# A change to a kernel

A Trainium2 kernel in Tile for eight cores. Each change is traced through the code before it is run; then its result is given, and at the end why.

## The inputs

From the reference program:

~~~python
kernel_name = 'mk_seq_preln_d1_jaxref_r4_bf00db'
~~~

The reference program's inputs, by name, type and shape, before any split over the cores:

~~~text
L0_attn_x: bfloat16 [1, 4096, 256]
L0_attn_rms_w: bfloat16 [256]
L0_attn_W_in: bfloat16 [256, 1024]
L0_attn_conv_w: bfloat16 [512, 1, 4]
L0_attn_conv_b: bfloat16 [512]
L0_attn_W_x: bfloat16 [512, 544]
L0_attn_W_dt: bfloat16 [512, 512]
L0_attn_A_log: bfloat16 [512, 16]
L0_attn_W_out: bfloat16 [512, 256]
L0_ffn_w1: bfloat16 [8, 256, 704]
L0_ffn_w3: bfloat16 [8, 256, 704]
L0_ffn_w2: bfloat16 [8, 704, 256]
~~~

## The kernel

This version passes the check below.

~~~python
import numpy as np
from contextlib import ExitStack
import concourse.tile as tile
from concourse import mybir, bass
from concourse.masks import make_identity
ALU = mybir.AluOpType
AF = mybir.ActivationFunctionType
BF = mybir.dt.bfloat16
F32 = mybir.dt.float32
G8 = [list(range(8))]
EPS = 1e-5
T = 512
H = 256
NS = 8
NCH = 8
def input_shard_spec():
    return {"L0_attn_A_log": (("core_a", "core_b"), "hbm")}
def kernel(tc, ins, outs):
    nc = tc.nc
    x_d = ins["L0_attn_x"]
    out = outs[0]
    tri = np.zeros((8, 8), np.float32)
    for r in range(8):
        tri[r, :r] = 1.0
    tri_d = nc.inline_tensor(tri, name="tri")
    with ExitStack() as st:
        const = st.enter_context(tc.tile_pool(name="const", bufs=1))
        work = st.enter_context(tc.tile_pool(name="work", bufs=2))
        dram = st.enter_context(tc.tile_pool(name="dram", bufs=1, space=bass.MemoryType.DRAM))
        ps_ = st.enter_context(tc.tile_pool(name="psum", bufs=1, space=bass.MemoryType.PSUM))
        big = st.enter_context(tc.tile_pool(name="big", bufs=2))
        sm = st.enter_context(tc.tile_pool(name="sm", bufs=2))
        def psum(tag, dtype=F32, shape=(128, T)):
            return ps_.tile(list(shape), dtype, name="ps_" + tag, tag=tag, bufs=2 if tag in ("A", "bx") else 1)
        fb = [big.tile([128, 4608], BF, name=f"fb{i}", tag="ffw", bufs=4) for i in range(4)]
        xb = big.tile([128, 2048], BF, name="xb", tag="wT")
        gb = [big.tile([128, 2048], BF, name=f"gb{i}", tag="G") for i in range(2)]
        dts = big.tile([128, 8, T], BF, name="dts", tag="ae", bufs=3)
        uTs = big.tile([128, 8, T], BF, name="uTs", tag="ae", bufs=3)
        def carve(buf, off, shape):
            v = buf[:, off:off + int(np.prod(shape))]
            pat = {1: "p a -> p a", 2: "p (a b) -> p a b", 3: "p (a b c) -> p a b c"}[len(shape)]
            return v.rearrange(pat, **dict(zip("abc"[:len(shape)], shape)))
        pid = nc.sync.partition_id()
        x_sb = carve(xb, 0, (4, 256))
        nc.sync.dma_start(out=x_sb.rearrange("i (pb par) d -> i pb (par d)", pb=2),
                          in_=x_d[0, bass.ds(pid * T, T), :].rearrange("(pb i par) d -> i pb (par d)", pb=2, par=2))
        xh_sb = carve(xb, 1024, (256,))
        nc.vector.memset(xh_sb, 0.0)
        nc.sync.dma_start(out=xh_sb[0:3, :], in_=x_d[0, bass.ds((pid + 7) % 8 * T + (T - 3), 3), :])
        def load(eng, t, src):
            eng.dma_start(out=t, in_=src)
            return t
        kp = "(k p) c -> p k c"
        wx = carve(fb[0], 0, (4, 544))
        wx_d = ins["L0_attn_W_x"][:, :].rearrange(kp, p=128)
        load(nc.scalar, wx[:, 0:2], wx_d[:, 0:2])
        alog = load(nc.scalar, const.tile([128, NS], BF, name="alog")[:], ins["L0_attn_A_log"][:, :])
        cw = load(nc.scalar, const.tile([128, 4, 4], BF, name="cw")[:], ins["L0_attn_conv_w"][:, :, :].rearrange("(b p) o k -> p b (o k)", p=128))
        load(nc.scalar, wx[:, 2:4], wx_d[:, 2:4])
        rmsw = load(nc.scalar, const.tile([128, 2], BF, name="rmsw")[:], ins["L0_attn_rms_w"][:].rearrange("(k p) -> p k", p=128))
        cb = load(nc.scalar, const.tile([128, 4], BF, name="cb")[:], ins["L0_attn_conv_b"][:].rearrange("(b p) -> p b", p=128))
        msk = const.tile([128, 8], F32, name="msk")
        nc.sync.dma_start(out=msk[:], in_=tri_d[bass.ds(pid, 1), :].rearrange("a b -> (a b)").partition_broadcast(128))
        wdt = load(nc.sync, carve(fb[0], 2176, (4, 512)), ins["L0_attn_W_dt"][:, :].rearrange(kp, p=128))
        win = load(nc.sync, carve(fb[1], 0, (2, 1024)), ins["L0_attn_W_in"][:, :].rearrange(kp, p=128))
        xF = const.tile([128, 4, 256], BF, name="xF")
        xv = x_d[0].rearrange("(m kk r t) d -> kk r t m d", m=4, kk=2, r=8)
        for kk in range(2):
            nc.sync.dma_start(out=xF[kk * 64:(kk + 1) * 64], in_=xv[kk, bass.ds(pid, 1)].rearrange("a t m d -> (a t) m d"))
        wo = load(nc.sync, const.tile([128, 4, 256], BF, name="wo")[:], ins["L0_attn_W_out"][:, :].rearrange(kp, p=128))
        ident = const.tile([128, 128], BF, name="ident")
        make_identity(nc, ident[:])
        def diag(o, src, n):
            nc.gpsimd.affine_select(o, src.unsqueeze(2).to_broadcast([128, n, 128]), [[0, n], [1, 128]],
                                    ALU.is_equal, 0.0, base=0, channel_multiplier=-1)
        ord_ = st.enter_context(ExitStack())
        ET = mybir.EngineType
        ord_.enter_context(tc.manual_schedule(engines={ET.Activation, ET.DVE, ET.PE, ET.Pool, ET.SP}))
        half = const.tile([128, 4], F32, name="half")
        nc.vector.memset(half[:], -0.5)
        zero = const.tile([128, T], BF, name="zero")
        nc.vector.memset(zero[:], 0.0)
        def keep_warm(n, tag="m"):
            ps = psum(tag)
            for _ in range(n):
                nc.tensor.matmul(ps[:], zero[:, 0:128], zero[:], start=True, stop=True)
        keep_warm(8)
        warm = const.tile([128, 1], F32, name="warm")
        nc.scalar.activation(warm[:], half[:, 0:1], AF.Exp)
        negA = const.tile([128, NS], F32, name="negA")
        nc.scalar.activation(negA[:], alog, AF.Exp)
        nc.scalar.activation(warm[:], half[:, 0:1], AF.Silu)
        def moments(mv, srcs):
            for b, src in enumerate(srcs):
                stt = work.tile([128, 6], F32, name="stt", tag="stt")
                nc.vector.bn_stats(stt[:], src)
                nc.vector.bn_aggr(mv[:, b, :], stt[:])
        def norm_scale(sc, var):
            nc.vector.tensor_scalar(sc, var, 1.0 + EPS, EPS * EPS, ALU.mult, ALU.add)
            nc.gpsimd.tensor_tensor(sc, sc, half[:, 0:sc.shape[1]], ALU.pow)
        wxT = carve(fb[2], 0, (4, T))
        Mx = carve(fb[3], 0, (4, T))
        for i in range(4):
            tp = psum("A" if i % 2 else "bx", BF)
            for k in range(4):
                nc.tensor.transpose(tp[:, k * 128:(k + 1) * 128], wx[:, k, i * 128:(i + 1) * 128], ident[:])
            nc.scalar.copy(wxT[:, i, :], tp[:])
        keep_warm(4)
        def mx(k, eng):
            ps = psum("g" if k % 2 else "o")
            for i in range(4):
                nc.tensor.matmul(ps[:], wxT[:, i, k * 128:(k + 1) * 128], wdt[:, i, :], start=(i == 0), stop=(i == 3))
            eng(Mx[:, k, :], ps[:])
        srcs = [x_sb[:, b, :] for b in range(4)] + [xh_sb]
        mv = const.tile([128, 5, 2], F32, name="mv")
        sc = const.tile([128, 5], F32, name="sc")
        moments(mv[:, 0:2], srcs[0:2])
        norm_scale(sc[:, 0:2], mv[:, 0:2, 1])
        moments(mv[:, 2:5], srcs[2:5])
        norm_scale(sc[:, 2:5], mv[:, 2:5, 1])
        xn = carve(fb[1], 2048, (5, 256))
        def xnorm(b):
            nc.vector.tensor_scalar(xn[:, b, :], srcs[b], mv[:, b, 0:1], sc[:, b:b + 1], ALU.subtract, ALU.mult)
        xnorm(0)
        xnorm(1)
        rwf = const.tile([128, 2], F32, name="rwf")
        nc.vector.tensor_copy(rwf[:], rmsw)
        cwf = const.tile([128, 4, 4], F32, name="cwf")
        nc.vector.tensor_copy(cwf[:], cw)
        cbf = const.tile([128, 4], F32, name="cbf")
        nc.vector.tensor_copy(cbf[:], cb)
        nc.vector.tensor_scalar(negA[:], negA[:], -1.0, None, ALU.mult)
        nc.vector.tensor_tensor(sc[:, 4:5], sc[:, 4:5], msk[:, 0:1], ALU.mult)
        xnorm(2)
        xnorm(3)
        xnorm(4)
        dcw = carve(fb[2], 2048, (12, 128))
        diag(dcw, cw[:, 0:3].rearrange("p b k -> p (b k)"), 12)
        mvF = const.tile([128, 4, 2], F32, name="mvF")
        scF = const.tile([128, 4], F32, name="scF")
        rsF = const.tile([128, 4], F32, name="rsF")
        diagA = const.tile([128, NS, 128], BF, name="diagA")
        diag(diagA[:], negA[:], NS)
        mx(0, nc.scalar.copy)
        mx(1, nc.scalar.copy)
        moments(mvF[:, 0:2], [xF[:, m, :] for m in range(2)])
        xnT = carve(fb[1], 3328, (2, 3 + T))
        xsp = carve(fb[3], 2048, (4, 3 + T))
        xsT = const.tile([128, 4, 2, H], BF, name="xsT")
        for k in range(2):
            tp = psum("m" if k else "y", BF, (128, T + 128))
            for b in range(5):
                nc.tensor.transpose(tp[:, b * 128:(b + 1) * 128], xn[:, b, k * 128:(k + 1) * 128], ident[:])
            o = xnT[:, k, 3:3 + T].rearrange("p (pb i par) -> p pb par i", pb=2, par=2)
            i = tp[:, 0:T].rearrange("p (pb par i) -> p pb par i", pb=2, par=2)
            if k:
                nc.scalar.mul(o, i, rwf[:, k:k + 1])
                nc.scalar.mul(xnT[:, k, 0:3], tp[:, T:T + 3], rwf[:, k:k + 1])
            else:
                nc.vector.tensor_scalar(o, i, rwf[:, k:k + 1], None, ALU.mult)
                nc.vector.tensor_scalar(xnT[:, k, 0:3], tp[:, T:T + 3], rwf[:, k:k + 1], None, ALU.mult)
        mx(2, nc.vector.tensor_copy)
        ph = psum("m", F32, (128, 4, 4))
        for c in range(4):
            for k in range(2):
                nc.tensor.matmul(ph[:, c, 0:3], win[:, k, c * 128:(c + 1) * 128], xnT[:, k, 0:3], start=(k == 0), stop=(k == 1))
        nc.vector.tensor_copy(xsp[:, :, 0:3], ph[:, :, 0:3])
        moments(mvF[:, 2:3], [xF[:, 2, :]])
        for c in (3, 0, 1, 2):
            ps = psum("bx" if c % 2 else "A")
            for k in range(2):
                nc.tensor.matmul(ps[:], win[:, k, c * 128:(c + 1) * 128], xnT[:, k, 3:3 + T], start=(k == 0), stop=(k == 1))
            if c in (3, 1):
                nc.vector.tensor_copy(xsp[:, c, 3:3 + T], ps[:])
            else:
                nc.scalar.copy(xsp[:, c, 3:3 + T], ps[:])
        mx(3, nc.scalar.copy)
        moments(mvF[:, 3:4], [xF[:, 3, :]])
        norm_scale(scF[:], mvF[:, :, 1])
        nc.vector.tensor_scalar(rsF[:], mvF[:, :, 1], EPS, None, ALU.add)
        nc.gpsimd.tensor_tensor(rsF[:], rsF[:], half[:, 0:4], ALU.pow)
        xnF = carve(gb[0], 0, (4, 256))
        xnFT = carve(gb[1], 0, (2, T))
        xln = const.tile([128, 4, 256], BF, name="xln")
        cv = carve(gb[0], 1024, (2, T))
        nc.vector.tensor_scalar(cv[:, 0, :], xsp[:, 3, 0:T], cwf[:, 3, 0:1], None, ALU.mult)
        for k in range(1, 4):
            nc.vector.tensor_scalar(cv[:, 1, :], xsp[:, 3, k:k + T], cwf[:, 3, k:k + 1], None, ALU.mult)
            nc.vector.tensor_tensor(cv[:, 0, :], cv[:, 0, :], cv[:, 1, :], ALU.add)
        def act_silu(c, src):
            nc.scalar.activation(xsT[:, c], src.rearrange("q (p two) -> q two p", two=2), AF.Silu, bias=cbf[:, c:c + 1])
        for m in range(4):
            nc.vector.tensor_scalar(xnF[:, m, :], xF[:, m, :], mvF[:, m, 0:1], scF[:, m:m + 1], ALU.subtract, ALU.mult)
        for c in range(3):
            ps = psum("A" if c % 2 else "bx")
            for k in range(4):
                nc.tensor.matmul(ps[:], dcw[:, c * 4 + k, :], xsp[:, c, k:k + T], start=(k == 0), stop=(k == 3))
            act_silu(c, ps[:])
            if c == 1:
                act_silu(3, cv[:, 0, :])
        BCs = const.tile([128, 8, 64], BF, name="BCs")
        BCr = const.tile([128, 8, 64], BF, name="BCr")
        dtr = const.tile([128, 8, 3, H], BF, name="dtr")
        uTr = const.tile([128, 8, 4, 128], BF, name="uTr")
        psb = psum("m", F32, (128, 4, 32))
        for b in range(4):
            for k in range(4):
                nc.tensor.matmul(psb[:, b, :], xsT[:, k, b % 2, b // 2 * 128:(b // 2 + 1) * 128], wx[:, k, 512:544], start=(k == 0), stop=(k == 3))
        for j in range(2):
            nc.vector.tensor_copy(BCs[:, j, :].rearrange("p (bc b n) -> p bc b n", bc=2, b=4),
                                  psb[:].rearrange("p b (bc j n) -> p j bc b n", bc=2, j=2)[:, j])
        nc.vector.tensor_copy(BCs[:, 2:8, :].rearrange("p (c j) f -> p c (j f)", c=3),
                              BCs[:, 0:2, :].rearrange("p j f -> p (j f)").unsqueeze(1).to_broadcast([128, 3, 128]))
        def dt(c):
            ps = psum("A" if c % 2 else "bx")
            for k in range(4):
                nc.tensor.matmul(ps[:], Mx[:, k, c * 128:(c + 1) * 128], xsT[:, k].rearrange("p a b -> p (a b)"), start=(k == 0), stop=(k == 3))
            nc.scalar.activation(dts[:, 2 * c, :], ps[:], AF.Softplus)
            nc.vector.tensor_copy(dts[:, 2 * c + 1, :], dts[:, 2 * c, :])
            u = us[c] = work.tile([128, 2, H], BF, name="u", tag="u")
            nc.vector.tensor_tensor(u[:].rearrange("p a b -> p (a b)"), dts[:, 2 * c, :], xsT[:, c].rearrange("p a b -> p (a b)"), ALU.mult)
        def u_t(c):
            tp = psum("y" if c % 2 else "m", BF, (128, 4, 128))
            for b in range(4):
                nc.tensor.transpose(tp[:, b, :], us[c][:, b % 2, b // 2 * 128:(b // 2 + 1) * 128], ident[:])
            nc.vector.tensor_copy(uTs[:, 2 * c, :], tp[:].rearrange("p b d -> p (b d)"))
            nc.vector.tensor_copy(uTs[:, 2 * c + 1, :], uTs[:, 2 * c, :])
        resT = const.tile([128, 4, T], BF, name="resT")
        def gate_t(k):
            tp = psum("o" if k else "g", BF)
            for m in range(4):
                nc.tensor.transpose(tp[:, m * 128:(m + 1) * 128], xnF[:, m, k * 128:(k + 1) * 128], ident[:])
            nc.vector.tensor_scalar(xnFT[:, k, :], tp[:], rwf[:, k:k + 1], None, ALU.mult)
        def gate(c):
            ps = psum("o" if c % 2 else "g")
            for k in range(2):
                nc.tensor.matmul(ps[:], win[:, k, 512 + c * 128:512 + (c + 1) * 128], xnFT[:, k, :], start=(k == 0), stop=(k == 1))
            nc.scalar.activation(resT[:, c, :], ps[:], AF.Silu)
        a2a = "R P S F -> S P R F"
        def exchange(o, i):
            with tc.collective(replica_groups=G8, shared_outs=[o], sems=1) as cc:
                inc = cc.remote_dma_broadcast_einops(o, i, remote_sem=cc.sems[0], rearrange=a2a)
                cc.wait_inc(cc.sems[0], inc, acquire=[o])
        us = {}
        exchange(BCr[:], BCs[:])
        for c in range(4):
            dt(c)
        for c in range(4):
            u_t(c)
        exchange(dtr[:, :, 0:2, :].rearrange("p s a h -> p s (a h)"), dts[:])
        exchange(uTr[:].rearrange("p s b d -> p s (b d)"), uTs[:])
        for k in range(2):
            gate_t(k)
        for c in range(4):
            gate(c)
        nc.scalar.activation(warm[:], half[:, 0:1], AF.Exp)
        Ct = const.tile([128, 2, 128], BF, name="Ct")
        ct = const.tile([128, 2, 128], BF, name="ct")
        nc.vector.tensor_copy(Ct[:].rearrange("p pb (s r) -> p pb s r", s=8),
                              BCr[:, :, 32:64].rearrange("p s (pb r) -> p pb s r", pb=2))
        tp = psum("m", BF, (128, 2, 128))
        for pb in range(2):
            nc.tensor.transpose(tp[:, pb, :], Ct[:, pb, :], ident[:])
        nc.vector.tensor_copy(ct[:], tp[:])
        scr = dram.tile([128, H], BF, name="scr")
        nc.sync.dma_start(out=scr[:], in_=ct[:].rearrange("p a b -> p (a b)"))
        BB = const.tile([128, 8, 34], BF, name="BB")
        cbe = const.tile([128, 8, 2, NS], F32, name="cbe")
        cbs = const.tile([128, 8, 2], F32, name="cbs")
        def blocks(o, par):
            return BCr[:, :, o:o + 32].rearrange("p s (pb par n) -> p s pb par n", pb=2, par=2)[:, :, :, par, :]
        nc.vector.tensor_copy(BB[:, :, 0:16].rearrange("p s (pb n) -> p s pb n", pb=2), blocks(0, 1))
        nc.vector.tensor_copy(BB[:, :, 16:32].rearrange("p s (pb n) -> p s pb n", pb=2), blocks(0, 0))
        nc.vector.tensor_tensor(cbe[:], blocks(0, 0), blocks(32, 0), ALU.mult)
        nc.vector.reduce_sum(cbs[:], cbe[:], axis=mybir.AxisListType.X)
        nc.vector.tensor_copy(BB[:, :, 32:34], cbs[:])
        cbcs, dBs, wTs, aes, Gs, bxs, hs, hps, ys_, ysns, yrs, w_, marks = ({} for _ in range(13))
        def load_c(s):
            t = cbcs[s] = big.tile([128, 2, NS, H], BF, name="cbc", tag="cbc")
            for par in range(2):
                nc.sync.dma_start(out=t[:, par].rearrange("p n t -> p (n t)"),
                                  in_=scr[s * 16 + par * 8:s * 16 + par * 8 + 8, :].rearrange("a t -> (a t)").partition_broadcast(128))
        def diag_b(s, part):
            if part == 0:
                dBs[s] = big.tile([128, 34, 128], BF, name="dB", tag="dB")
            a, b = ((0, 16), (16, 34))[part]
            diag(dBs[s][:, a:b], BB[:, s, a:b], b - a)
        load_c(0)
        load_c(1)
        diag_b(0, 0)
        diag_b(0, 1)
        for m in range(4):
            nc.vector.tensor_scalar(xln[:, m, :], xF[:, m, :], mvF[:, m, 0:1], rsF[:, m:m + 1], ALU.subtract, ALU.mult)
        def pair_dt(s):
            nc.vector.tensor_tensor(dtr[:, s, 2, :], dtr[:, s, 0, :], dtr[:, s, 1, :], ALU.add)
        def pair_cut(s):
            nc.vector.memset(dtr[:, s, 2, 0:1], 1e30)
        def odd_decay(s, g):
            if g == 0:
                wTs[s] = big.tile([128, 2, NS, 128], BF, name="wT", tag="wT")
            sl = slice(4 * g, 4 * g + 4)
            for pb in range(2):
                ps = psum("A")
                nc.tensor.matmul(ps[:], dtr[:, s, 1, pb * 128:(pb + 1) * 128], diagA[:, sl, :].rearrange("p a b -> p (a b)"), start=True, stop=True)
                nc.scalar.activation(wTs[s][:, pb, sl, :].rearrange("p a b -> p (a b)"), ps[:], AF.Exp)
        def odd_times_u(s, g):
            t = wTs[s][:, :, 4 * g:4 * g + 4, :]
            nc.vector.tensor_tensor(t, t, uTr[:, s, 0:4:2, :].unsqueeze(2).to_broadcast([128, 2, 4, 128]), ALU.mult)
        def decays(s, g):
            if g == 0:
                aes[s] = big.tile([128, 2, NS, H], BF, name="ae", tag="ae", bufs=3)
                Gs[s] = big.tile([128, NS, H], BF, name="G", tag="G")
            for n in range(4 * g, 4 * g + 4):
                nc.scalar.activation(aes[s][:, :, n, :], dtr[:, s, 0:3:2, :], AF.Exp, scale=negA[:, n:n + 1])
            sl = slice(4 * g, 4 * g + 4)
            nc.gpsimd.tensor_tensor(Gs[s][:, sl, :], aes[s][:, 0, sl, :], cbcs[s][:, 0, sl, :], ALU.mult)
        def bx(s, g):
            n0 = 2 * g
            t = bxs[s, g] = psum("bx", F32, (128, 2, H))
            for pb in range(2):
                nc.tensor.matmul(t[:, :, pb * 128:(pb + 1) * 128], uTr[:, s, pb * 2 + 1, :], dBs[s][:, pb * 8 + n0:pb * 8 + n0 + 2, :], start=(pb == 0), stop=False, skip_group_check=True)
            for pb in range(2):
                for j in range(2):
                    nc.tensor.matmul(t[:, j, pb * 128:(pb + 1) * 128], wTs[s][:, pb, n0 + j, :], dBs[s][:, 16 + pb * 8 + n0 + j, :], start=False, stop=(s == 0 and pb == 1 and j == 1), skip_group_check=True)
            if s:
                nc.tensor.matmul(t[:, :, 0], ident[:], a0h[s][:, n0:n0 + 2], start=False, stop=True, skip_group_check=True)
        a0h = {}
        a0 = const.tile([128, NCH, NS], F32, name="a0")
        dt0 = const.tile([128, NCH], F32, name="dt0")
        def first_decays():
            nc.vector.tensor_tensor(dt0[:], dtr[:, :, 0, 0], dtr[:, :, 1, 0], ALU.add)
            nc.vector.tensor_tensor(a0[:], dt0[:].unsqueeze(2).to_broadcast([128, NCH, NS]), negA[:].unsqueeze(1).to_broadcast([128, NCH, NS]), ALU.mult)
        def carry(s, gg):
            sl = slice(4 * gg, 4 * gg + 4)
            if gg == 0:
                a0h[s] = work.tile([128, NS], BF, name="a0h", tag="a0h")
            nc.vector.tensor_tensor(a0h[s][:, sl], a0[:, s, sl], hs[s - 1, gg][:, :, H - 1], ALU.mult)
        def scans(s, g):
            gg, n0 = g // 2, 2 * g
            if g % 2 == 0:
                hs[s, gg] = sm.tile([128, 4, H], BF, name="h", tag=f"h{gg}")
            h = hs[s, gg]
            k = g % 2 * 2
            marks[s, g] = nc.vector.tensor_tensor_scan(h[:, k:k + 2, :].rearrange("p n t -> p (n t)"), aes[s][:, 1, n0:n0 + 2, :].rearrange("p n t -> p (n t)"),
                                                   bxs[s, g][:].rearrange("p n t -> p (n t)"), 0.0, ALU.mult, ALU.add)
        def times_c(s, gg):
            sl = slice(4 * gg, 4 * gg + 4)
            hc = sm.tile([128, 4, H], BF, name="hc", tag="hc")
            gh = sm.tile([128, 4, H], BF, name="gh", tag="gh")
            h = hs[s, gg]
            nc.vector.tensor_tensor(hc[:], h[:], cbcs[s][:, 1, sl, :], ALU.mult)
            nc.vector.tensor_tensor(gh[:, :, 1:H], h[:, :, 0:H - 1], Gs[s][:, sl, 1:H], ALU.mult)
            if s:
                nc.vector.tensor_tensor(gh[:, :, 0], hs[s - 1, gg][:, :, H - 1], Gs[s][:, sl, 0], ALU.mult)
            else:
                nc.vector.memset(gh[:, :, 0:1], 0.0)
            hps[s, gg] = hc, gh
        def y_acc(s, gg):
            if gg == 0:
                y = ys_[s] = psum("y", F32, (128, 2, H))
                for pb in range(2):
                    nc.tensor.matmul(y[:, 0, pb * 128:(pb + 1) * 128], uTr[:, s, pb * 2, :], dBs[s][:, 32 + pb, :], start=(pb == 0), stop=False, skip_group_check=True)
            y = ys_[s]
            hc, gh = hps[s, gg]
            for par, o in ((1, hc), (0, gh)):
                for j in range(4):
                    nc.tensor.matmul(y[:, par, :], ident[:], o[:, j, :], start=False, stop=(gg == 1 and j == 3), skip_group_check=True)
        def y_out(s):
            ysns[s] = sm.tile([128, 8, 32, 2], BF, name="ysn", tag="ysn")
            nc.scalar.copy(ysns[s][:], ys_[s][:].rearrange("p par (r i) -> p r i par", r=8))
        def y_send(s):
            yr = yrs[s] = sm.tile([128, 8, 64], BF, name="yr", tag="yr", bufs=3)
            with tc.collective(replica_groups=G8, shared_outs=[yr[:]], sems=1) as cc:
                inc = cc.remote_dma_broadcast_einops(yr[:], ysns[s][:].rearrange("p r i a -> p r (i a)"), remote_sem=cc.sems[0], rearrange=a2a)
                cc.wait_inc(cc.sems[0], inc, acquire=[yr[:]])
        def load_ffn(e, after):
            t = big.tile([128, 4608], BF, name="ffw", tag="ffw", bufs=4)
            w1, w3, w2 = carve(t, 0, (2, 704)), carve(t, 1408, (2, 704)), carve(t, 2816, (6, 256))
            w_[e] = t, w2
            for o, i in ((w1, ins["L0_ffn_w1"][e].rearrange("(k p) f -> p k f", p=128)),
                         (w3, ins["L0_ffn_w3"][e].rearrange("(k p) f -> p k f", p=128)),
                         (w2[:, 0:5, :], ins["L0_ffn_w2"][e, 0:640, :].rearrange("(k p) f -> p k f", p=128)),
                         (w2[0:64, 5, :], ins["L0_ffn_w2"][e, 640:704, :])):
                d = nc.sync.dma_start(out=o, in_=i)
                tc.add_manual_dep(d.ins, after.ins.name, mybir.DependencyInfo(mybir.DependencyClass.Sync, mybir.DependencyReason.DATA), reason="behind the exchange")
        F = {"oo": psum("o", F32, (128, 2, 256))}
        def geo(u):
            m, kks = u
            return m, kks, 64 * len(kks), slice(kks[0] * 64, kks[-1] * 64 + 64)
        def ffn_in(u):
            m, kks, n, ts = geo(u)
            ys = sm.tile([128, 4, len(kks), 64], BF, name="ys", tag="ys", bufs=1)
            yz = sm.tile([128, 4, n], BF, name="yz", tag="yz", bufs=1)
            for i, kk in enumerate(kks):
                yv = yrs.pop(2 * m + kk)[:].rearrange("p (c j) t -> p j c t", j=2)
                nc.vector.tensor_tensor(ys[:, :, i, :], yv[:, 0], yv[:, 1], ALU.add)
            nc.vector.tensor_tensor(yz[:], ys[:].rearrange("p c k t -> p c (k t)"), resT[:, :, m * 128 + ts.start:m * 128 + ts.stop], ALU.mult)
            pso = F["o", u] = psum("bx", F32, (128, 256))[0:n] if m == 3 else F["oo"][:, m % 2, :]
            nc.tensor.matmul(pso, ident[:, ts], xF[:, m, :], start=True, stop=False, skip_group_check=True)
            nc.tensor.matmul(pso, ident[:, ts], xln[:, m, :], start=False, stop=False, skip_group_check=True)
            for c in range(4):
                nc.tensor.matmul(pso, yz[:, c, :], wo[:, c, :], start=False, stop=(c == 3), skip_group_check=True)
        def ffn_norm(u):
            m, kks, n, ts = geo(u)
            mv2 = F["mv", u] = work.tile([128, 1, 2], F32, name="mv2", tag="mv2")[0:n]
            rs2 = F["rs", u] = work.tile([128, 1], F32, name="rs2", tag="rs2")[0:n]
            stt = work.tile([128, 6], F32, name="stt2", tag="stt2")[0:n]
            nc.vector.bn_stats(stt, F["o", u])
            nc.vector.bn_aggr(mv2[:, 0, :], stt)
            nc.vector.tensor_scalar(rs2, mv2[:, :, 1], EPS, None, ALU.add)
            nc.gpsimd.tensor_tensor(rs2, rs2, half[0:n, 0:1], ALU.pow)
        def ffn_norm2(u):
            m, kks, n, ts = geo(u)
            nb = work.tile([128, 1], F32, name="nb", tag="nb")[0:n]
            nc.vector.tensor_scalar(nb, F["mv", u][:, 0, 0:1], F["rs", u], -1.0, ALU.mult, ALU.mult)
            xf = sm.tile([128, 256], BF, name="xf", tag="xf", bufs=1)[0:n]
            nc.scalar.activation(xf, F["o", u], AF.Identity, bias=nb, scale=F["rs", u])
            tp = psum("m", BF, (128, 2, n))
            for k in range(2):
                nc.tensor.transpose(tp[:, k, :], xf[:, k * 128:(k + 1) * 128], ident[0:n, 0:n])
            F["x", u] = sm.tile([128, 2, n], BF, name="xfT", tag="xfT", bufs=1)
            nc.scalar.copy(F["x", u][:], tp[:])
        def ffn_up(u, f0, f1, tags=("g", "m")):
            m, kks, n, ts = geo(u)
            x = F["x", u]
            gp, up = (psum(t, F32, (128, f1 - f0, n)) for t in tags)
            for i, ps in ((0, gp), (1, up)):
                for f in range(f0, f1):
                    for a, kk in enumerate(kks):
                        c = slice(a * 64, a * 64 + 64)
                        for k in range(2):
                            o = i * 1408 + k * 704 + f * 128
                            nc.tensor.matmul(ps[:, f - f0, c], w_[2 * m + kk][0][:, o:o + 128], x[:, k, c], start=(k == 0), stop=(k == 1))
            th = sm.tile([128, f1 - f0, n], F32, name="th", tag="th")
            nc.scalar.activation(th[:], gp[:], AF.Tanh, scale=0.5)
            F["u", u, f0] = gp, up, th
        def ffn_down(u, f0, f1):
            m, kks, n, ts = geo(u)
            gp, up, th = F["u", u, f0]
            sg = sm.tile([128, f1 - f0, n], BF, name="sg", tag="sg")
            hT = sm.tile([128, f1 - f0, n], BF, name="hT", tag="hT")
            nc.vector.scalar_tensor_tensor(sg[:], th[:], 1.0, gp[:], ALU.add, ALU.mult)
            nc.vector.scalar_tensor_tensor(hT[:], up[:], 0.5, sg[:], ALU.mult, ALU.mult)
            for f in range(f0, f1):
                kr = 64 if f == 5 else 128
                for a, kk in enumerate(kks):
                    c = slice(a * 64, a * 64 + 64)
                    nc.tensor.matmul(F["o", u][c, :], hT[0:kr, f - f0, c], w_[2 * m + kk][1][0:kr, f, :], start=False, stop=(f == 5), skip_group_check=True)
        def ffn_out(u):
            m, kks, n, ts = geo(u)
            osb = sm.tile([128, 256], BF, name="osb", tag="osb")[0:n]
            oall = sm.tile([128, 8, 256], BF, name="oall", tag="oall", bufs=1)[0:n]
            nc.scalar.copy(osb, F["o", u])
            with tc.collective(replica_groups=G8, shared_outs=[oall], sems=1, stream="out") as cc:
                inc = cc.remote_dma_broadcast_einops(oall, osb, remote_sem=cc.sems[0], repeat="R p f -> S p R f")
                cc.wait_inc(cc.sems[0], inc, acquire=[oall])
            for a, kk in enumerate(kks):
                t0 = (2 * m + kk) * T
                nc.sync.dma_start(out=out[0, t0:t0 + T, :].rearrange("(r t) d -> t r d", r=8), in_=oall[a * 64:(a + 1) * 64])
        pair = (0, 1)
        pair_dt(0)
        odd_decay(0, 0)
        first_decays()
        pair_cut(0)
        odd_times_u(0, 0)
        diag_b(1, 0)
        decays(0, 0)
        bx(0, 0)
        bx(0, 1)
        odd_decay(0, 1)
        pair_dt(1)
        decays(0, 1)
        nc.scalar.activation(a0[:], a0[:], AF.Exp)
        for g in range(2):
            odd_decay(1, g)
        for s in range(NCH):
            nx = s + 1 < NCH
            u_in = (s // 2 - 1, pair) if s >= 2 and s % 2 == 0 else None
            u_mid = (s // 2 - 1, pair) if s >= 3 and s % 2 == 1 else None
            if s:
                y_out(s - 1)
                y_send(s - 1)
            if s >= 4 and s % 2 == 0:
                ffn_out((s // 2 - 2, pair))
            if nx:
                diag_b(s + 1, 1)
            scans(s, 0)
            if s == 0:
                odd_times_u(0, 1)
            if nx:
                pair_cut(s + 1)
            bx(s, 2)
            if u_mid:
                ffn_norm(u_mid)
            if nx:
                decays(s + 1, 0)
            scans(s, 1)
            bx(s, 3)
            for e in {6: (5, 6), 7: (7,)}.get(s, (s - 1,) if s else ()):
                load_ffn(e, marks[s, 1])
            if nx:
                odd_times_u(s + 1, 0)
            if u_mid:
                ffn_norm2(u_mid)
            times_c(s, 0)
            if u_mid:
                ffn_up(u_mid, 0, 3)
            y_acc(s, 0)
            if nx:
                carry(s + 1, 0)
                decays(s + 1, 1)
            scans(s, 2)
            if nx:
                odd_times_u(s + 1, 1)
                if u_mid:
                    ffn_down(u_mid, 0, 3)
                    ffn_up(u_mid, 3, 6)
            elif u_mid:
                ffn_up(u_mid, 3, 6, ("A", "A"))
            scans(s, 3)
            if nx:
                bx(s + 1, 0)
                bx(s + 1, 1)
            if s + 2 < NCH:
                odd_decay(s + 2, 0)
                odd_decay(s + 2, 1)
            times_c(s, 1)
            y_acc(s, 1)
            if nx:
                carry(s + 1, 1)
            if s + 2 < NCH:
                load_c(s + 2)
                diag_b(s + 2, 0)
                pair_dt(s + 2)
            if u_mid and nx:
                ffn_down(u_mid, 3, 6)
            if u_in:
                ffn_in(u_in)
        y_out(7)
        y_send(7)
        u2, ua, ub = (2, pair), (3, (0,)), (3, (1,))
        ffn_in(ua)
        ffn_norm(ua)
        ffn_down(u2, 0, 3)
        ffn_down(u2, 3, 6)
        ffn_out(u2)
        ffn_norm2(ua)
        ffn_up(ua, 0, 6)
        ffn_in(ub)
        ffn_norm(ub)
        ffn_down(ua, 0, 6)
        ffn_norm2(ub)
        ffn_out(ua)
        ffn_up(ub, 0, 6)
        ffn_down(ub, 0, 6)
        ffn_out(ub)
        ord_.close()
~~~

## The check

Each version is built for the chip and then run in the instruction-level simulator with its race detector on. The run must end, and the outputs must be finite and agree with the reference within bounds. A version can fail by a data race, a semaphore race, a deadlock, NaN or inf, wrong values, a read of memory that it has not written, or a refusal by the build. The simulator fills memory that was never written with NaN and refuses most reads of bytes that still belong to an earlier tile. Tile gives a tile its slot at its first write; tiles of one tag take their slots in the order in which the code first writes them, while other ready work may be reordered; a deadlock over slots is found when the kernel is built. The race detector takes semaphore waits and drains, with what follows from them, as order. Queue order serves between TensorE's matmuls and transposes, except in the row-tile case below; on another engine it does not order a compute instruction's write after an earlier compute instruction's read, whatever the distance. It also counts as data races, when nothing orders them, two engines on one PSUM bank and 32-partition quadrant, reads included; two matmuls from different row tiles of one tiling mode into one bank and quadrant; and two Pool instructions in which different Q7 cores both read or both write the same 16 partitions, the cores being counted from each operand's start partition. A wait on an engine's compute instruction covers its earlier compute instructions. Most reads of SBUF or PSUM bytes last written under another tensor's name are refused, padding included.

## Change 1, to the kernel above

~~~diff
--- before.py
+++ after.py
@@ -14,7 +14,7 @@
 NS = 8
 NCH = 8
 def input_shard_spec():
-    return {"L0_attn_A_log": (("core_a", "core_b"), "hbm")}
+    return {"L0_attn_A_log": (("core_a", "core_b"), "hbm"), "L0_attn_W_dt": (None, ("core_a", "core_b", "hbm"))}
 def kernel(tc, ins, outs):
     nc = tc.nc
     x_d = ins["L0_attn_x"]
@@ -58,12 +58,12 @@
         alog = load(nc.scalar, const.tile([128, NS], BF, name="alog")[:], ins["L0_attn_A_log"][:, :])
         cw = load(nc.scalar, const.tile([128, 4, 4], BF, name="cw")[:], ins["L0_attn_conv_w"][:, :, :].rearrange("(b p) o k -> p b (o k)", p=128))
         load(nc.scalar, wx[:, 2:4], wx_d[:, 2:4])
-        rmsw = load(nc.scalar, const.tile([128, 2], BF, name="rmsw")[:], ins["L0_attn_rms_w"][:].rearrange("(k p) -> p k", p=128))
-        cb = load(nc.scalar, const.tile([128, 4], BF, name="cb")[:], ins["L0_attn_conv_b"][:].rearrange("(b p) -> p b", p=128))
         msk = const.tile([128, 8], F32, name="msk")
         nc.sync.dma_start(out=msk[:], in_=tri_d[bass.ds(pid, 1), :].rearrange("a b -> (a b)").partition_broadcast(128))
-        wdt = load(nc.sync, carve(fb[0], 2176, (4, 512)), ins["L0_attn_W_dt"][:, :].rearrange(kp, p=128))
+        rmsw = load(nc.sync, const.tile([128, 2], BF, name="rmsw")[:], ins["L0_attn_rms_w"][:].rearrange("(k p) -> p k", p=128))
+        wdt = load(nc.sync, carve(fb[0], 2176, (4, 64)), ins["L0_attn_W_dt"][:, :].rearrange(kp, p=128))
         win = load(nc.sync, carve(fb[1], 0, (2, 1024)), ins["L0_attn_W_in"][:, :].rearrange(kp, p=128))
+        cb = load(nc.sync, const.tile([128, 4], BF, name="cb")[:], ins["L0_attn_conv_b"][:].rearrange("(b p) -> p b", p=128))
         xF = const.tile([128, 4, 256], BF, name="xF")
         xv = x_d[0].rearrange("(m kk r t) d -> kk r t m d", m=4, kk=2, r=8)
         for kk in range(2):
@@ -100,18 +100,22 @@
             nc.vector.tensor_scalar(sc, var, 1.0 + EPS, EPS * EPS, ALU.mult, ALU.add)
             nc.gpsimd.tensor_tensor(sc, sc, half[:, 0:sc.shape[1]], ALU.pow)
         wxT = carve(fb[2], 0, (4, T))
-        Mx = carve(fb[3], 0, (4, T))
+        Mxs = carve(fb[0], 2432, (4, 64))
+        Mx = carve(fb[3], 0, (8, 256))
         for i in range(4):
             tp = psum("A" if i % 2 else "bx", BF)
             for k in range(4):
                 nc.tensor.transpose(tp[:, k * 128:(k + 1) * 128], wx[:, k, i * 128:(i + 1) * 128], ident[:])
             nc.scalar.copy(wxT[:, i, :], tp[:])
-        keep_warm(4)
-        def mx(k, eng):
-            ps = psum("g" if k % 2 else "o")
+        ps = psum("g", F32, (128, 4, 64))
+        for k in range(4):
             for i in range(4):
-                nc.tensor.matmul(ps[:], wxT[:, i, k * 128:(k + 1) * 128], wdt[:, i, :], start=(i == 0), stop=(i == 3))
-            eng(Mx[:, k, :], ps[:])
+                nc.tensor.matmul(ps[:, k, :], wxT[:, i, k * 128:(k + 1) * 128], wdt[:, i, :], start=(i == 0), stop=(i == 3))
+        nc.scalar.copy(Mxs, ps[:])
+        with tc.collective(replica_groups=G8, shared_outs=[Mx], sems=1) as cc:
+            inc = cc.remote_dma_broadcast_einops(Mx, Mxs.rearrange("p k c -> p (k c)"), remote_sem=cc.sems[0], repeat="R p f -> S p R f")
+            cc.wait_inc(cc.sems[0], inc, acquire=[Mx])
+        Mxv = Mx.rearrange("p r (k c) -> p r k c", k=4)
         srcs = [x_sb[:, b, :] for b in range(4)] + [xh_sb]
         mv = const.tile([128, 5, 2], F32, name="mv")
         sc = const.tile([128, 5], F32, name="sc")
@@ -142,8 +146,6 @@
         rsF = const.tile([128, 4], F32, name="rsF")
         diagA = const.tile([128, NS, 128], BF, name="diagA")
         diag(diagA[:], negA[:], NS)
-        mx(0, nc.scalar.copy)
-        mx(1, nc.scalar.copy)
         moments(mvF[:, 0:2], [xF[:, m, :] for m in range(2)])
         xnT = carve(fb[1], 3328, (2, 3 + T))
         xsp = carve(fb[3], 2048, (4, 3 + T))
@@ -160,7 +162,6 @@
             else:
                 nc.vector.tensor_scalar(o, i, rwf[:, k:k + 1], None, ALU.mult)
                 nc.vector.tensor_scalar(xnT[:, k, 0:3], tp[:, T:T + 3], rwf[:, k:k + 1], None, ALU.mult)
-        mx(2, nc.vector.tensor_copy)
         ph = psum("m", F32, (128, 4, 4))
         for c in range(4):
             for k in range(2):
@@ -171,15 +172,10 @@
             ps = psum("bx" if c % 2 else "A")
             for k in range(2):
                 nc.tensor.matmul(ps[:], win[:, k, c * 128:(c + 1) * 128], xnT[:, k, 3:3 + T], start=(k == 0), stop=(k == 1))
-            if c in (3, 1):
+            if c == 3:
                 nc.vector.tensor_copy(xsp[:, c, 3:3 + T], ps[:])
             else:
                 nc.scalar.copy(xsp[:, c, 3:3 + T], ps[:])
-        mx(3, nc.scalar.copy)
-        moments(mvF[:, 3:4], [xF[:, 3, :]])
-        norm_scale(scF[:], mvF[:, :, 1])
-        nc.vector.tensor_scalar(rsF[:], mvF[:, :, 1], EPS, None, ALU.add)
-        nc.gpsimd.tensor_tensor(rsF[:], rsF[:], half[:, 0:4], ALU.pow)
         xnF = carve(gb[0], 0, (4, 256))
         xnFT = carve(gb[1], 0, (2, T))
         xln = const.tile([128, 4, 256], BF, name="xln")
@@ -188,10 +184,12 @@
         for k in range(1, 4):
             nc.vector.tensor_scalar(cv[:, 1, :], xsp[:, 3, k:k + T], cwf[:, 3, k:k + 1], None, ALU.mult)
             nc.vector.tensor_tensor(cv[:, 0, :], cv[:, 0, :], cv[:, 1, :], ALU.add)
+        moments(mvF[:, 3:4], [xF[:, 3, :]])
+        norm_scale(scF[:], mvF[:, :, 1])
+        nc.vector.tensor_scalar(rsF[:], mvF[:, :, 1], EPS, None, ALU.add)
+        nc.gpsimd.tensor_tensor(rsF[:], rsF[:], half[:, 0:4], ALU.pow)
         def act_silu(c, src):
             nc.scalar.activation(xsT[:, c], src.rearrange("q (p two) -> q two p", two=2), AF.Silu, bias=cbf[:, c:c + 1])
-        for m in range(4):
-            nc.vector.tensor_scalar(xnF[:, m, :], xF[:, m, :], mvF[:, m, 0:1], scF[:, m:m + 1], ALU.subtract, ALU.mult)
         for c in range(3):
             ps = psum("A" if c % 2 else "bx")
             for k in range(4):
@@ -215,7 +213,7 @@
         def dt(c):
             ps = psum("A" if c % 2 else "bx")
             for k in range(4):
-                nc.tensor.matmul(ps[:], Mx[:, k, c * 128:(c + 1) * 128], xsT[:, k].rearrange("p a b -> p (a b)"), start=(k == 0), stop=(k == 3))
+                nc.tensor.matmul(ps[:], Mxv[:, 2 * c:2 * c + 2, k, :], xsT[:, k].rearrange("p a b -> p (a b)"), start=(k == 0), stop=(k == 3))
             nc.scalar.activation(dts[:, 2 * c, :], ps[:], AF.Softplus)
             nc.vector.tensor_copy(dts[:, 2 * c + 1, :], dts[:, 2 * c, :])
             u = us[c] = work.tile([128, 2, H], BF, name="u", tag="u")
@@ -225,7 +223,7 @@
             for b in range(4):
                 nc.tensor.transpose(tp[:, b, :], us[c][:, b % 2, b // 2 * 128:(b // 2 + 1) * 128], ident[:])
             nc.vector.tensor_copy(uTs[:, 2 * c, :], tp[:].rearrange("p b d -> p (b d)"))
-            nc.vector.tensor_copy(uTs[:, 2 * c + 1, :], uTs[:, 2 * c, :])
+            nc.gpsimd.tensor_copy(uTs[:, 2 * c + 1, :], uTs[:, 2 * c, :])
         resT = const.tile([128, 4, T], BF, name="resT")
         def gate_t(k):
             tp = psum("o" if k else "g", BF)
@@ -233,7 +231,7 @@
                 nc.tensor.transpose(tp[:, m * 128:(m + 1) * 128], xnF[:, m, k * 128:(k + 1) * 128], ident[:])
             nc.vector.tensor_scalar(xnFT[:, k, :], tp[:], rwf[:, k:k + 1], None, ALU.mult)
         def gate(c):
-            ps = psum("o" if c % 2 else "g")
+            ps = psum("A" if c % 2 else "bx")
             for k in range(2):
                 nc.tensor.matmul(ps[:], win[:, k, 512 + c * 128:512 + (c + 1) * 128], xnFT[:, k, :], start=(k == 0), stop=(k == 1))
             nc.scalar.activation(resT[:, c, :], ps[:], AF.Silu)
@@ -244,17 +242,12 @@
                 cc.wait_inc(cc.sems[0], inc, acquire=[o])
         us = {}
         exchange(BCr[:], BCs[:])
-        for c in range(4):
-            dt(c)
-        for c in range(4):
-            u_t(c)
-        exchange(dtr[:, :, 0:2, :].rearrange("p s a h -> p s (a h)"), dts[:])
-        exchange(uTr[:].rearrange("p s b d -> p s (b d)"), uTs[:])
-        for k in range(2):
-            gate_t(k)
-        for c in range(4):
-            gate(c)
-        nc.scalar.activation(warm[:], half[:, 0:1], AF.Exp)
+        dt(0)
+        for m in range(4):
+            nc.vector.tensor_scalar(xnF[:, m, :], xF[:, m, :], mvF[:, m, 0:1], scF[:, m:m + 1], ALU.subtract, ALU.mult)
+        dt(1)
+        dt(2)
+        dt(3)
         Ct = const.tile([128, 2, 128], BF, name="Ct")
         ct = const.tile([128, 2, 128], BF, name="ct")
         nc.vector.tensor_copy(Ct[:].rearrange("p pb (s r) -> p pb s r", s=8),
@@ -262,9 +255,23 @@
         tp = psum("m", BF, (128, 2, 128))
         for pb in range(2):
             nc.tensor.transpose(tp[:, pb, :], Ct[:, pb, :], ident[:])
+        for k in range(2):
+            gate_t(k)
+        dtr_in = dtr[:, :, 0:2, :].rearrange("p s a h -> p s (a h)")
+        uTr_in = uTr[:].rearrange("p s b d -> p s (b d)")
+        with tc.collective(replica_groups=G8, shared_outs=[dtr_in, uTr_in], sems=2) as cc:
+            inc = cc.remote_dma_broadcast_einops(dtr_in, dts[:], remote_sem=cc.sems[0], rearrange=a2a)
+            for c in range(4):
+                u_t(c)
+            inc2 = cc.remote_dma_broadcast_einops(uTr_in, uTs[:], remote_sem=cc.sems[1], rearrange=a2a)
+            cc.wait_inc(cc.sems[0], inc, acquire=[dtr_in])
+            cc.wait_inc(cc.sems[1], inc2, acquire=[uTr_in])
         nc.vector.tensor_copy(ct[:], tp[:])
         scr = dram.tile([128, H], BF, name="scr")
         nc.sync.dma_start(out=scr[:], in_=ct[:].rearrange("p a b -> p (a b)"))
+        for c in range(4):
+            gate(c)
+        nc.scalar.activation(warm[:], half[:, 0:1], AF.Exp)
         BB = const.tile([128, 8, 34], BF, name="BB")
         cbe = const.tile([128, 8, 2, NS], F32, name="cbe")
         cbs = const.tile([128, 8, 2], F32, name="cbs")
@@ -491,20 +498,19 @@
             if nx:
                 pair_cut(s + 1)
             bx(s, 2)
+            if nx:
+                decays(s + 1, 0)
+            scans(s, 1)
             if u_mid:
                 ffn_norm(u_mid)
-            if nx:
-                decays(s + 1, 0)
-            scans(s, 1)
             bx(s, 3)
             for e in {6: (5, 6), 7: (7,)}.get(s, (s - 1,) if s else ()):
                 load_ffn(e, marks[s, 1])
             if nx:
                 odd_times_u(s + 1, 0)
+            times_c(s, 0)
             if u_mid:
                 ffn_norm2(u_mid)
-            times_c(s, 0)
-            if u_mid:
                 ffn_up(u_mid, 0, 3)
             y_acc(s, 0)
             if nx:
~~~

### Trace

1. The hunks in order.
 a. `input_shard_spec` adds a shard of `L0_attn_W_dt` on its second axis.
 b. `rmsw` and `cb` loads move to `nc.sync`; `wdt` shrinks to (4, 64) at `fb[0]` 2176.
 c. `Mxs` (4, 64) goes at `fb[0]` 2432, and `Mx` becomes (8, 256) at `fb[3]` 0. `keep_warm(4)` and `mx` are replaced by one PSUM tile "g", a ScalarE copy and a broadcast with one semaphore.
 d. The four `mx` calls go, the c == 1 copy moves to ScalarE, and the `mvF`/`scF`/`rsF` block moves later.
 e. `dt` reads `Mxv`, the second `uTs` copy goes to Pool, and `gate` uses tags "A"/"bx".
 f. The `xnF` writes move after `dt(0)`. The `Ct` copy and its transposes (tag "m") now precede `gate_t` and `u_t`. One collective with two semaphores encloses `u_t`, and the `ct` copy comes after it. `gate` and the `warm` Exp follow the `scr` store.
 g. In the main loop `ffn_norm`, `ffn_norm2` and `times_c` change places.

2. Shapes of b and c. 512 columns over 8 cores are 64 per core, so `wdt` is 4·64 = 256 elements, 2176 to 2432, and `Mxs` runs from 2432 to 2688, inside 4608 and clear of `wx` (0 to 2176). `Mx` is 8·256 = 2048 elements, ending where `xsp` starts at 2048. The PSUM tile is 4·64·4 = 1024 bytes, inside a bank. No overlap remains.

3. Contents of `Mx`: does `dt(c)` read the right columns? Core r sends its 64 columns for four k, placed at `Mx[:, r, k*64:...]`. `Mxv[:, 2 * c:2 * c + 2, k, :]` takes ranks 2c and 2c+1, which are columns 128c to 128c+127. For c = 3 these are ranks 6 and 7, columns 384 to 511. `cc.wait_inc(cc.sems[0], inc, acquire=[Mx])` stands before these reads. The mapping is correct.

4. Accumulation in the "g" tile: four groups share the bank, each with `start=(i == 0)`. A first matmul clears the whole bank's bits, as the Trainium skill's PSUM page states. Group k ends (i = 3) before group k+1 starts, and cleared bits leave the data intact. Nothing is lost.

5. The moved `xnF`: it reads `scF`, written by `norm_scale(scF[:], ...)` above, and `gate_t` reads it after `dt(3)`. `rwf` still has its load before its copy. `cv` at `gb[0]` 1024 and `xnF` at 0 to 1024 do not meet. These close.

6. `nc.gpsimd.tensor_copy(uTs[:, 2 * c + 1, :], uTs[:, 2 * c, :])` has both operands in SBUF on the same 128 partitions, so each Q7 core keeps to its own 16; Pool is legal there. The cross-engine read after the VectorE write gets Tile's semaphore.

7. Slots of tag "u". `work` has `bufs=2`, and `u = us[c] = work.tile([128, 2, H], BF, name="u", tag="u")` takes four tiles. `us[0]` and `us[1]` fill both slots. The VectorE product of `dt(2)` writes `us[2]` and needs the slot of `us[0]`, whose last readers are the TensorE transposes of `u_t(0)`. Before the change TensorE ran `dt(0)` to `dt(3)` matmuls and then `u_t(0)` directly. Those matmuls need only `xsT`, `Mx` and PSUM slots freed by earlier ScalarE reads, so TensorE reached `u_t(0)` while VectorE stood at `us[2]`, and the slot came free.

8. Does that still hold after the change? `tc.manual_schedule(engines={ET.Activation, ET.DVE, ET.PE, ET.Pool, ET.SP})` covers both engines, so the written order is taken as each queue's order.
 TensorE: `dt(0..3)` matmuls, `nc.tensor.transpose(tp[:, pb, :], Ct[:, pb, :], ident[:])` twice, `gate_t(0)`, `gate_t(1)`, then `u_t(0)`.
 VectorE: `dt(0)` copy and u, four `xnF`, `dt(1)` copy and u, `dt(2)` copy and u, `dt(3)` copy and u, then the `Ct` copy.
 The `us[2]` write waits for `u_t(0)` on TensorE. `u_t(0)` stands behind the `Ct` transposes. They wait for the VectorE write of `Ct`, which stands behind the `us[2]` write. That is a closed cycle, independent of data arrival.

9. Could the `Ct` copy go ahead of `us[2]`? Its input `BCr` is acquired in `exchange`, so as free ready work it could. Manual scheduling for VectorE leaves no such freedom on this reading, and the rest of the kernel is written to suit a fixed order: the last `ffn_up` takes ("A", "A") because "g" and "m" are still held.

10. A second place: tag "m" has one buffer, since `bufs=2 if tag in ("A", "bx") else 1`. The `Ct` transposes write one "m" tile, read by `nc.vector.tensor_copy(ct[:], tp[:])`. Between the two, `u_t(0)` takes `psum("y" if c % 2 else "m", ...)`, another "m" tile, whose first write needs the first released. The inner `tp` is local to `u_t`, so the outer name still denotes the `Ct` tile.
 VectorE has the `uTs` copy of `u_t(0)` before the `ct` copy. The `uTs` copy waits for the `u_t(0)` transposes, these wait for the slot, and the slot waits for the `ct` copy behind it. A second cycle stands even if the first were absent.

11. The remaining places. `gate` on "A"/"bx" follows tiles already read by Softplus. In the collective each broadcast has its own semaphore, so no wait can be met by the other's increments. At odd s, `ffn_norm` still reads `F["o", u]` after its matmuls in the previous trip and still precedes `ffn_norm2`; `times_c` before `ffn_norm2` uses "hc"/"gh" tiles freed by `y_acc` of the earlier trip. No cycle arises there.

12. Weighing: two slot cycles between TensorE and VectorE, on "u" (two slots) and on PSUM "m" (one slot), both present under the written order. A slot deadlock is found at the build, before any value or race could be seen. The doubt is only whether VectorE may run a later copy early. The forecast is a deadlock.

Verdict before the run: it deadlocks (chance of passing: 6 in 100).

### Result

The version was refused by the build.

~~~text
AssertionError: matmul: the stationary operand (lhsT) lowers to [[4608, 128], [256, 2], [1, 64]], which must be a [K, M] pattern with exactly one free dimension (got 3 dims including the partition dim); slice or rearrange lhsT so its free dims merge (the compiler back end: "RHS AP can only have one free dimension")
~~~

## Trying a fix

The refused `lhsT` pattern [[4608, 128], [256, 2], [1, 64]] is `Mxv[:, 2 * c:2 * c + 2, k, :]`: 4608 is the `fb[3]` row, 256 one rank's four blocks of 64, 2 the ranks, 64 their columns. The change's rank-major `Mx` leaves 256 between runs of 64, so they cannot merge; the old `Mx[:, k, ...]` gave 128 adjacent columns. The repair needs one run per matmul. Each rank's 64 columns can fill their own 64 output partitions, which keeps the broadcast and needs no extra copy. Every other printed stationary operand is one run. The build stopped before scheduling, so the cycles of steps 8 and 10 stand behind this message. Both pass through the early `Ct` transposes; moving those behind the collective, next to the `ct` copy, opens both without more slots.

~~~diff
--- before.py
+++ after.py
@@ -213,6 +213,7 @@
         def dt(c):
             ps = psum("A" if c % 2 else "bx")
-            for k in range(4):
-                nc.tensor.matmul(ps[:], Mxv[:, 2 * c:2 * c + 2, k, :], xsT[:, k].rearrange("p a b -> p (a b)"), start=(k == 0), stop=(k == 3))
+            for j in range(2):
+                for k in range(4):
+                    nc.tensor.matmul(ps[j * 64:(j + 1) * 64, :], Mxv[:, 2 * c + j, k, :], xsT[:, k].rearrange("p a b -> p (a b)"), start=(k == 0), stop=(k == 3))
             nc.scalar.activation(dts[:, 2 * c, :], ps[:], AF.Softplus)
             nc.vector.tensor_copy(dts[:, 2 * c + 1, :], dts[:, 2 * c, :])
@@ -253,7 +254,4 @@
         nc.vector.tensor_copy(Ct[:].rearrange("p pb (s r) -> p pb s r", s=8),
                               BCr[:, :, 32:64].rearrange("p s (pb r) -> p pb s r", pb=2))
-        tp = psum("m", BF, (128, 2, 128))
-        for pb in range(2):
-            nc.tensor.transpose(tp[:, pb, :], Ct[:, pb, :], ident[:])
         for k in range(2):
             gate_t(k)
@@ -267,4 +265,7 @@
             cc.wait_inc(cc.sems[0], inc, acquire=[dtr_in])
             cc.wait_inc(cc.sems[1], inc2, acquire=[uTr_in])
+        tp = psum("m", BF, (128, 2, 128))
+        for pb in range(2):
+            nc.tensor.transpose(tp[:, pb, :], Ct[:, pb, :], ident[:])
         nc.vector.tensor_copy(ct[:], tp[:])
         scr = dram.tile([128, H], BF, name="scr")
~~~

Each `lhsT` becomes [[4608, 128], [1, 64]]. The two groups of a `ps` tile use the same rows of the array and separate quadrants, so neither `start` clears the other's bits. TensorE now reaches `u_t(0)` after `gate_t`, whose `xnF` precedes `us[2]` on VectorE, and the `Ct` tile takes "m" only after the copy in `u_t(2)`. No space is added. The risk is Pool work inside the collective or another fault not yet shown; a pass is likelier than not. Chance of passing: 70 in 100.

The patched version passed the check.

The run confirms that the build accepts `Mxv[:, 2 * c + j, k, :]` and that values, slots and order hold in the simulator; the patched version was not run on a chip. It cures the refusal and keeps the broadcast. It gives up the early `Ct` transposes, and `dt` issues 32 matmuls instead of 16. No run tested the `Ct` move alone, so the cycles are not proven. More buffers for "u" with an earlier `ct` copy could open them too.

## Why change 1 failed

The deciding rule is that a stationary operand may have exactly one free dimension. It comes from the build's message. Correct columns do not satisfy it: two free dims, the inner one of step 1 as here, merge only if the outer step equals the length of the inner run. Before the change `Mx[:, k, c * 128:(c + 1) * 128]` kept to it, since all columns of one k lay side by side whichever `c` was asked for.

On a chip. The build refuses this version, so no program exists and nothing reaches a chip.

The trace in hindsight. Step 3 went wrong. It asked only whether "`dt(c)` read the right columns" and ended "The mapping is correct". The values were right, but the pattern was never written out as steps and counts or held against what a stationary operand may be.

Steps 7 to 10 found two slot cycles, on "u" and on PSUM "m". They are likely real in the written order, but no run shows them: the matmul was refused first, and the patched version moves the `Ct` transposes behind `u_t` together with the cure of the operand. Step 12 ranked a slot deadlock as the first failure, without allowing for an operand check at the matmul call itself. A side remark in step 9 is loose: the `ffn_up` with ("A", "A") is the last in the loop, not the last of all, since `ffn_up(ua, 0, 6)` and `ffn_up(ub, 0, 6)` follow on "g" and "m"; its conclusion does not rest on that.

To carry over. When a change re-lays a matmul's stationary operand, for instance gathered by rank, write its pattern as step and count per dim and check that the free dims merge into one.
